# A change to a kernel

A Trainium2 kernel in Tile for eight cores. Each change is traced through the code before it is run; then its result is given, and at the end why.

## The inputs

From the reference program:

~~~python
kernel_name = 'mk_conv_seq_d2_conv_nchw256_8c2a18'
~~~

The reference program's inputs, by name, type and shape, before any split over the cores:

~~~text
x: bfloat16 [4, 256, 56, 56]
L0_conv_w1: bfloat16 [128, 256]
L0_conv_b1: bfloat16 [128]
L0_conv_g1: bfloat16 [128]
L0_conv_be1: bfloat16 [128]
L0_conv_w2: bfloat16 [128, 4, 3, 3]
L0_conv_b2: bfloat16 [128]
L0_conv_g2: bfloat16 [128]
L0_conv_be2: bfloat16 [128]
L0_conv_w3: bfloat16 [32, 256, 4]
L0_conv_b3: bfloat16 [32, 256]
L0_conv_g3: bfloat16 [32, 256]
L0_conv_be3: bfloat16 [32, 256]
L0_conv_g4: bfloat16 [256]
L0_conv_be4: bfloat16 [256]
L1_conv_Wq: bfloat16 [256, 256]
L1_conv_Wk: bfloat16 [256, 256]
L1_conv_Wv: bfloat16 [256, 256]
L1_conv_gamma: bfloat16 [1]
~~~

## The kernel

This version passes the check below.

~~~python
import ml_dtypes
import numpy as np
from concourse import bass, mybir
from concourse.libnrt import (
    PhysicalAddress,
    get_dma_mask_from_physical,
    logical_to_physical_core_id,
)
F32 = mybir.dt.float32
BF = mybir.dt.bfloat16
AF = mybir.ActivationFunctionType
OP = mybir.AluOpType
AX = mybir.AxisListType
ET = mybir.EngineType
GROUPS = [list(range(8))]
NPOS = 12544.0
NCH = 4
CW = 392
OWN = 1568
KEYS = 3136
MT = 25
EPS = 1e-5
def _on_act(pg, cb):
    return pg % 2 == cb % 2 or (pg, cb) in ((0, 3), (4, 1))
def _cb_order(pg):
    return (0, 1, 2, 3) if pg % 2 == 0 else (1, 0, 3, 2)
SHIFT = 5.75
DEN_MIN = 1e-30
DEN_MAX = 1e36
def input_shard_spec():
    return {"x": (("core_a", "core_b"), None, None, None)}
def _consts():
    k = np.arange(128)
    f = np.zeros((128, 187 + 32), np.float32)
    f[:, 0:128] = np.eye(128)
    f[:, 128:160] = k[:, None] // 4 == np.arange(32)[None, :]
    f[:, 160:168] = (k[:, None] // 4) % 8 == np.arange(8)[None, :]
    f[:, 168:172] = k[:, None] % 4 == np.arange(4)[None, :]
    def sel(n, scale):
        i = np.arange(8 * n)
        return (i[:, None] % n == np.arange(n)[None, :]) * np.asarray(scale, np.float32)[None, :]
    f[0:16, 172:174] = sel(2, [-1 / 8, 1 / 8])
    f[0:72, 174:183] = sel(9, [1 / NPOS] * 8 + [-1 / NPOS])
    f[0:32, 183:187] = sel(4, [-1 / 8, 1 / 8, -1 / 8, 1 / 8])
    for p in range(32):
        for cb in range(4):
            f[32 * cb:32 * cb + 32, 187 + p] = not _on_act(p // 4, cb)
    e = np.zeros((32, 5, 128), np.float32)
    for h in range(4):
        e[np.arange(32), h, 4 * np.arange(32) + h] = 1.0
    e[:, 4, :] = e[:, 0:4, :].sum(1)
    b = np.zeros((128, 128 + 128 + 512 + 640 + 32), np.float32)
    b[:, 0:128] = np.eye(128)
    b[:, 128:256] = k[:, None] // 4 == k[None, :] // 4
    for j in range(4):
        b[4 * (k // 4) + j, 256 + 128 * j + k] = 1.0
    b[:32, 768:1408] = e.reshape(32, 640)
    b[:, 1408:1440] = k[:, None] % 32 == np.arange(32)[None, :]
    m = np.zeros((2, 128, 2), np.float32)
    m[0, :, 1] = 1.0
    m[1, :, 0] = 1.0
    return f, b.astype(ml_dtypes.bfloat16), m
def _peer_sends(tc, cc, src, dst, sem):
    for arm in tc.SwitchCoreId([ET.Pool], n=128):
        me = arm.pa.phys
        pa = PhysicalAddress.from_phys(me ^ 1)
        cc.remote_dma(
            dst, src, remote_sem=sem, pid=pa.pnc, routing_id=pa.rid,
            dma_engine_mask=get_dma_mask_from_physical(me, me ^ 1),
        )
def kernel(tc, ins, outs):
    nc = tc.nc
    out = outs[0]
    x = ins["x"]
    cf, cb, cm = _consts()
    cf_d = nc.inline_tensor(cf, name="cf32")
    cb_d = nc.inline_tensor(cb, name="cbf16")
    cm_d = nc.inline_tensor(cm, name="cmask")
    half = nc.sync.partition_id() % 2
    with tc.tile_pool(name="main", bufs=1) as P:
        X = P.tile([128, 2, 28, 56], BF, name="X")
        XH = P.tile([128, 2, 2, 56], BF, name="XH")
        w1n = P.tile([128, 256], BF, name="w1n")
        CF = P.tile([128, 219], F32, name="CF")
        CB = P.tile([128, 1440], BF, name="CB")
        CM = P.tile([128, 2], F32, name="CM")
        w2n = P.tile([128, 36], BF, name="w2n")
        nc.scalar.dma_start(out=w1n[:], in_=ins["L0_conv_w1"][:, :])
        nc.scalar.dma_start(out=CB[:, 0:256], in_=cb_d[:, 0:256])
        for s in range(2):
            own = x[:, :, bass.ds(half * 28 + 14 * s, 14), :].rearrange("o (k p) h w -> p (o k) h w", p=128)
            nc.sync.dma_start(out=X[:, :, 14 * s:14 * s + 14, :], in_=own)
        nc.scalar.dma_start(out=CF[:], in_=cf_d[:, :])
        nc.scalar.dma_start(out=w2n[:], in_=ins["L0_conv_w2"][:, :, :, :].rearrange("k i a b -> k (i a b)"))
        for s in range(2):
            row = x[:, :, bass.ds(half * 27 + 28 * s, 1), :].rearrange("o (k p) h w -> p (o k) (h w)", p=128)
            nc.sync.dma_start(out=XH[:, :, s, :], in_=row)
        def vec(name, n, tag):
            t = P.tile([128, n], BF, name=tag + "b")
            nc.sync.dma_start(out=t[:], in_=ins[name][:].rearrange("(k p) -> p k", p=128))
            return t
        def widen(t, tag):
            f = P.tile(list(t.shape), F32, name=tag)
            nc.vector.tensor_copy(out=f[:], in_=t[:])
            return f
        bf = {n: vec("L0_conv_" + n, 1, n) for n in ("g1", "be1")}
        nc.sync.dma_start(out=CM[:], in_=cm_d[bass.ds(half, 1), :, :].rearrange("o p f -> p (o f)"))
        bf.update({n: vec("L0_conv_" + n, 1, n) for n in ("g2", "be2")})
        w3n = P.tile([32, 256, 4], BF, name="w3n")
        nc.scalar.dma_start(out=w3n[:], in_=ins["L0_conv_w3"][:, :, :])
        nc.scalar.dma_start(out=CB[:, 256:1440], in_=cb_d[:, 256:1440])
        g3n = P.tile([32, 2, 256], BF, name="g3n")
        nc.scalar.dma_start(out=g3n[:, 0, :], in_=ins["L0_conv_g3"][:, :])
        nc.scalar.dma_start(out=g3n[:, 1, :], in_=ins["L0_conv_be3"][:, :])
        bf.update({n: vec("L0_conv_" + n, 2, n) for n in ("g4", "be4")})
        Wn = P.tile([128, 3, 2, 256], BF, name="Wn")
        for i, n in enumerate(("L1_conv_Wq", "L1_conv_Wk", "L1_conv_Wv")):
            nc.sync.dma_start(out=Wn[:, i], in_=ins[n][:, :].rearrange("(k p) c -> p k c", p=128))
        gam = P.tile([128, 1], BF, name="gam")
        nc.sync.dma_start(out=gam[:], in_=ins["L1_conv_gamma"][:].unsqueeze(0).broadcast_to([128, 1]))
        idf = CF[:, 0:128]
        mask = CF[:, 128:160]
        mask8 = CF[:, 160:168]
        e4 = CF[:, 168:172]
        SEL = {2: CF[0:16, 172:174], 9: CF[0:72, 174:183], 4: CF[0:32, 183:187]}
        dmask = CF[:, 187:219]
        fold = CB[:, 1408:1440]
        idb = CB[:, 0:128]
        gsum = CB[:, 128:256]
        def pick(j):
            return CB[:, 256 + 128 * j:384 + 128 * j]
        def sel(h):
            return CB[0:32, 768 + h * 128:768 + (h + 1) * 128]
        Y1 = P.tile([128, 30, 58], BF, name="Y1")
        nc.gpsimd.memset(Y1[:, :, 0:58:57], 0.0)
        Y2 = P.tile([128, 13, 128], BF, name="Y2")
        Y2f = Y2[:].rearrange("p a b -> p (a b)")
        nc.gpsimd.memset(Y2[:, 12, :], 0.0)
        ones = P.tile([128, 128], BF, name="ones")
        nc.vector.memset(ones[:], 1.0)
        eps = P.tile([128, 1], F32, name="eps")
        nc.vector.memset(eps[:], EPS)
        nc.scalar.preload_act_table_set("natural_log_exp_and_others")
        def rsqrt(out, in_, scale=1.0):
            nc.scalar.activation(out=out, in_=in_, func=AF.Ln, bias=eps[:], scale=scale)
            nc.scalar.activation(out=out, in_=out, func=AF.Exp, scale=-0.5)
        def all_send(ps, stat, k, tag):
            tp = ps.tile([128, 512], F32, name="ps")
            nc.tensor.transpose(tp[0:k, 0:128], stat, idf)
            snd = P.tile([k, 128], F32, name="snd" + tag)
            rcv = P.tile([8 * k, 128], F32, name="rcv" + tag)
            nc.vector.tensor_copy(out=snd[:], in_=tp[0:k, 0:128])
            with tc.collective(replica_groups=GROUPS, shared_outs=[rcv[:]], sems=1) as cc:
                inc = cc.remote_dma_broadcast_einops(rcv[:], snd[:], remote_sem=cc.sems[0], repeat="R p f -> S (R p) f")
                cc.wait_inc(cc.sems[0], inc, acquire=[rcv[:]])
            return rcv
        def all_sum(ps, rcv, k, tag):
            o = ps.tile([128, 512], F32, name="ps")
            nc.tensor.matmul(o[:, 0:k], lhsT=rcv[:], rhs=SEL[k], start=True, stop=True)
            t = P.tile([128, k], F32, name="tot" + tag)
            nc.vector.tensor_copy(out=t[:], in_=o[:, 0:k])
            return t
        def bn_coeffs(t, g, be, w, tag, meanwhile=None):
            nv = P.tile([128, w], F32, name="nv" + tag)
            a = P.tile([128, w], F32, name="a" + tag)
            d = P.tile([128, w], F32, name="d" + tag)
            for i in range(w):
                nc.vector.scalar_tensor_tensor(out=nv[:, i:i + 1], in0=t[:, 2 * i:2 * i + 1], scalar=t[:, 2 * i:2 * i + 1], in1=t[:, 2 * i + 1:2 * i + 2], op0=OP.mult, op1=OP.subtract)
            rsqrt(a[:], nv[:], -1.0)
            if meanwhile:
                meanwhile()
            nc.vector.tensor_tensor(out=a[:], in0=a[:], in1=g[:], op=OP.mult)
            for i in range(w):
                nc.vector.scalar_tensor_tensor(out=d[:, i:i + 1], in0=a[:, i:i + 1], scalar=t[:, 2 * i:2 * i + 1], in1=be[:, i:i + 1], op0=OP.mult, op1=OP.add)
            return a, d
        def finish_stats(st, tag):
            mv = P.tile([128, 2], F32, name="mv" + tag)
            nc.vector.bn_aggr(out=mv[:], in_=st[:])
            nc.vector.scalar_tensor_tensor(out=mv[:, 1:2], in0=mv[:, 0:1], scalar=mv[:, 0:1], in1=mv[:, 1:2], op0=OP.mult, op1=OP.add)
            return mv
        def local_stats(parts, tag):
            st = P.tile([128, len(parts), 6], F32, name="st" + tag)
            for i, p in enumerate(parts):
                nc.vector.bn_stats(out=st[:, i, :], in_=p)
            return finish_stats(st, tag)
        def affine_relu(eng, out, in_, a, d):
            if eng is nc.scalar:
                nc.scalar.activation(out=out, in_=in_, func=AF.Relu, bias=d, scale=a)
            else:
                nc.vector.tensor_scalar(out=out, in0=in_, scalar1=a, scalar2=d, op0=OP.mult, op1=OP.add)
                nc.vector.tensor_scalar(out=out, in0=out, scalar1=0.0, scalar2=None, op0=OP.max)
        w1T = P.tile([128, 2, 128], BF, name="w1T")
        BD = P.tile([128, 9, 32, 4], BF, name="BD")
        w2T = P.tile([128, 9, 128], BF, name="w2T")
        W3T = P.tile([128, 256], BF, name="W3T")
        GW = P.tile([128, 256], F32, name="GW")
        WW = P.tile([128, 4, 256], BF, name="WW")
        be3T = P.tile([128, 2, 32], F32, name="be3T")
        mu0 = P.tile([128, 2], F32, name="mu0")
        WZ = P.tile([128, 4, 8, 128], F32, name="WZ")
        nc.vector.memset(WZ[:], 0.0)
        WZb = WZ[:].bitcast(BF)
        dT = P.tile([128, 2, 32], F32, name="dT")
        dZ = P.tile([128, 2, 4, 8], F32, name="dZ")
        ndZ = P.tile([128, 2, 4, 8], F32, name="ndZ")
        cst = P.tile([128, 2], F32, name="cst")
        WvT = P.tile([128, 2, 256], F32, name="WvT")
        BT = P.tile([128, 2, 256], BF, name="BT")
        nS = P.tile([128, 1], F32, name="nS")
        with (
            tc.psum_pool(name="psA", bufs=2) as ps,
            tc.psum_pool(name="psP", bufs=1) as psp,
            tc.psum_pool(name="psY", bufs=5) as psy,
            tc.manual_schedule(engines={ET.PE, ET.Activation, ET.DVE}),
        ):
            for t in range(9):
                nc.gpsimd.tensor_tensor(
                    out=BD[:, t], in0=w2n[:].rearrange("p (i t) -> p t i", t=9)[:, t:t + 1, :].broadcast_to([128, 32, 4]),
                    in1=mask.unsqueeze(2).broadcast_to([128, 32, 4]), op=OP.mult)
            tp = ps.tile([128, 1024], BF, name="ps")
            for k in range(2):
                nc.tensor.transpose(tp[:, k * 128:(k + 1) * 128], w1n[:, k * 128:(k + 1) * 128], idb)
            nc.vector.tensor_copy(out=w1T[:], in_=tp[:, 0:256].rearrange("p (a b) -> p a b", a=2))
            y1 = []
            for t in range(4):
                y = psy.tile([128, 512], F32, name="y")
                for k in range(2):
                    nc.tensor.matmul(y[:, 0:CW], lhsT=w1T[:, k, :], rhs=X[:, k, 7 * t:7 * t + 7, :].rearrange("p a b -> p (a b)"), start=(k == 0), stop=(k == 1))
                y1.append(y)
            yh = psy.tile([128, 512], F32, name="y")
            for k in range(2):
                nc.tensor.matmul(yh[:, 0:112], lhsT=w1T[:, k, :], rhs=XH[:, k, :, :].rearrange("p a b -> p (a b)"), start=(k == 0), stop=(k == 1))
            mv1 = local_stats([y[:, 0:CW] for y in y1], "1")
            rcv1 = all_send(ps, mv1[:], 2, "1")
            g1, be1 = widen(bf["g1"], "g1f"), widen(bf["be1"], "be1f")
            for t0, n in ((0, 8), (8, 1)):
                tp = psp.tile([128, 1024], BF, name="pp")
                for t in range(n):
                    nc.tensor.transpose(tp[:, t * 128:(t + 1) * 128], BD[:, t0 + t].rearrange("p a b -> p (a b)"), idb)
                nc.scalar.copy(out=w2T[:, t0:t0 + n, :], in_=tp[:, 0:n * 128].rearrange("p (a b) -> p a b", b=128))
            T1 = all_sum(ps, rcv1, 2, "1")
            w3p = psp.tile([128, 512], F32, name="pp")
            for h in range(4):
                nc.tensor.matmul(w3p[:, 0:256], lhsT=sel(h), rhs=w3n[:, :, h], start=(h == 0), stop=(h == 3))
            nc.tensor.matmul(w3p[:, 256:512], lhsT=sel(4), rhs=g3n[:, 0, :], start=True, stop=True)
            a1, d1 = bn_coeffs(T1, g1, be1, 1, "1", lambda: nc.vector.tensor_copy(out=W3T[:], in_=w3p[:, 0:256]))
            am = P.tile([128, 2], F32, name="am")
            dm = P.tile([128, 2], F32, name="dm")
            nc.gpsimd.tensor_scalar(out=am[:], in0=CM[:], scalar1=a1[:], scalar2=None, op0=OP.mult)
            nc.gpsimd.tensor_scalar(out=dm[:], in0=CM[:], scalar1=d1[:], scalar2=None, op0=OP.mult)
            def halo(s):
                affine_relu(nc.scalar, Y1[:, 29 * s, 1:57], yh[:, 56 * s:56 * s + 56], am[:, s:s + 1], dm[:, s:s + 1])
            for t in range(4):
                affine_relu(nc.vector if t % 2 else nc.scalar, Y1[:, 1 + 7 * t:8 + 7 * t, 1:57], y1[t][:, 0:CW].rearrange("p (a b) -> p a b", b=56), a1[:], d1[:])
                if t % 2 == 0:
                    halo(t // 2)
            nc.vector.tensor_tensor(out=GW[:], in0=w3p[:, 256:512], in1=W3T[:], op=OP.mult)
            zc = []
            st2 = P.tile([128, 4, 6], F32, name="st2")
            for t in range(4):
                z = psy.tile([128, 512], F32, name="y")
                for tap in range(9):
                    ky, kx = tap // 3, tap % 3
                    nc.tensor.matmul(z[:, 0:CW].rearrange("p (a b) -> p a b", b=56), lhsT=w2T[:, tap, :], rhs=Y1[:, 7 * t + ky:7 * t + ky + 7, kx:kx + 56], start=(tap == 0), stop=(tap == 8))
                zc.append(z)
                if t in (0, 1):
                    wj = psp.tile([128, 512], F32, name="pp")
                    for j in range(2):
                        nc.tensor.matmul(wj[:, 256 * j:256 * j + 256], lhsT=pick(2 * t + j), rhs=W3T[:], start=True, stop=True)
                if t == 2:
                    tp = psp.tile([128, 1024], BF, name="pp")
                    for i in range(2):
                        for k in range(2):
                            nc.tensor.transpose(tp[:, (2 * i + k) * 32:(2 * i + k) * 32 + 32], g3n[:, i, k * 128:(k + 1) * 128], idb[0:32, 0:32])
                nc.vector.bn_stats(out=st2[:, t, :], in_=z[:, 0:CW])
                if t in (0, 1):
                    nc.vector.tensor_tensor(out=WW[:, 2 * t:2 * t + 2, :], in0=wj[:].rearrange("p (a b) -> p a b", a=2), in1=W3T[:].unsqueeze(1).broadcast_to([128, 2, 256]), op=OP.mult)
                if t == 2:
                    mu = P.tile([128, 2, 32], F32, name="mu")
                    nc.vector.tensor_copy(out=be3T[:], in_=tp[:, 64:128].rearrange("p (k q) -> p k q", k=2))
                    nc.scalar.activation(out=mu[:], in_=tp[:, 0:64].rearrange("p (k q) -> p k q", k=2), func=AF.Abs, scale=0.8)
                    nc.vector.tensor_tensor(out=mu[:], in0=mu[:], in1=be3T[:], op=OP.add)
                    nc.vector.tensor_reduce(out=mu0[:], in_=mu[:], axis=AX.X, op=OP.add)
            mv2 = finish_stats(st2, "2")
            rcv2 = all_send(ps, mv2[:], 2, "2")
            g2, be2 = widen(bf["g2"], "g2f"), widen(bf["be2"], "be2f")
            g4, be4 = widen(bf["g4"], "g4f"), widen(bf["be4"], "be4f")
            gamf = widen(gam, "gamf")
            g4s = P.tile([128, 2], BF, name="g4s")
            nc.vector.tensor_tensor(out=g4s[:], in0=g4[:], in1=g4[:], op=OP.mult)
            T2 = all_sum(ps, rcv2, 2, "2")
            tp2 = psp.tile([128, 1024], BF, name="pp")
            for k in range(2):
                for m in range(2):
                    nc.tensor.transpose(tp2[:, m * 256 + k * 128:m * 256 + k * 128 + 128], Wn[:, 2, k, m * 128:(m + 1) * 128], idb)
            a2, d2 = bn_coeffs(T2, g2, be2, 1, "2")
            for t in range(4):
                affine_relu(nc.vector if t % 2 else nc.scalar, Y2f[:, CW * t:CW * t + CW], zc[t][:, 0:CW], a2[:], d2[:])
            YT = P.tile([128, 13, 129], BF, name="YT")
            nc.gpsimd.memset(YT[:], 1.0)
            gp = psy.tile([128, 512], F32, name="y")
            def gram(t0, n):
                for t in range(t0, t0 + n):
                    rows = 128 if t < 12 else 32
                    nc.tensor.matmul(gp[:, 0:129], lhsT=YT[0:rows, t, 0:128], rhs=YT[0:rows, t, :], start=(t == 0), stop=(t == 12))
            groups = ((0, 3), (3, 3), (6, 3), (9, 4))
            for i, (t0, n) in enumerate(groups):
                tp = ps.tile([128, 1024], BF, name="ps")
                for t in range(n):
                    nc.tensor.transpose(tp[:, t * 128:t * 128 + 128], Y2[:, t0 + t, :], idb)
                src = tp[:, 0:n * 128].rearrange("p (a b) -> p a b", b=128)
                if i % 2 == 0:
                    nc.scalar.copy(out=YT[:, t0:t0 + n, 0:128], in_=src)
                else:
                    nc.vector.tensor_copy(out=YT[:, t0:t0 + n, 0:128], in_=src)
                if i:
                    gram(*groups[i - 1])
            gram(*groups[-1])
            gm = P.tile([128, 32, 4], F32, name="gm")
            g9 = P.tile([128, 9], F32, name="g9")
            sh = P.tile([128, 1], BF, name="sh")
            nc.scalar.copy(out=sh[:], in_=gp[:, 128:129])
            mr = ps.tile([128, 512], F32, name="ps")
            for j in range(4):
                nc.tensor.matmul(mr[:, j:j + 1], lhsT=pick(j), rhs=sh[:], start=True, stop=True)
            nc.vector.tensor_tensor(out=gm[:], in0=gp[:, 0:128].rearrange("p (g j) -> p g j", j=4), in1=mask.unsqueeze(2).broadcast_to([128, 32, 4]), op=OP.mult)
            nc.vector.tensor_copy(out=g9[:, 8:9], in_=gp[:, 128:129])
            nc.vector.tensor_reduce(out=g9[:, 0:4], in_=gm[:].rearrange("p g j -> p j g"), axis=AX.X, op=OP.add)
            nc.vector.tensor_copy(out=g9[:, 4:8], in_=mr[:, 0:4])
            rcv3 = all_send(ps, g9[:], 9, "3")
            nc.vector.tensor_scalar(out=WvT[:], in0=tp2[:, 0:512].rearrange("p (a b) -> p a b", a=2), scalar1=gamf[:], scalar2=None, op0=OP.mult)
            bp = psp.tile([128, 512], F32, name="pp")
            for k in range(2):
                nc.tensor.matmul(bp[:, 0:256], lhsT=Wn[:, 0, k, 0:128], rhs=Wn[:, 1, k, :], start=(k == 0), stop=(k == 1))
            T9 = all_sum(ps, rcv3, 9, "3")
            for k in range(2):
                nc.tensor.matmul(bp[:, 256:512], lhsT=Wn[:, 0, k, 128:256], rhs=Wn[:, 1, k, :], start=(k == 0), stop=(k == 1))
            C4 = P.tile([128, 4], F32, name="C4")
            nc.vector.scalar_tensor_tensor(out=C4[:], in0=T9[:, 4:8], scalar=T9[:, 8:9], in1=T9[:, 0:4], op0=OP.mult, op1=OP.add)
            CG = P.tile([128, 4, 128], BF, name="CG")
            qm = ps.tile([128, 512], F32, name="ps")
            for j in range(4):
                if j == 1:
                    nc.scalar.activation(out=CG[:, j, :], in_=gsum, func=AF.Copy, scale=C4[:, j:j + 1])
                else:
                    nc.vector.tensor_scalar(out=CG[:, j, :], in0=gsum, scalar1=C4[:, j:j + 1], scalar2=None, op0=OP.mult)
            for n, j in enumerate((0, 2, 1, 3)):
                nc.tensor.matmul(qm[:, 0:256], lhsT=CG[:, j, :], rhs=WW[:, j, :], start=(n == 0), stop=(n == 3))
            MD = P.tile([128, 2, 32], BF, name="MD")
            nc.vector.tensor_scalar(out=MD[:, 0, :], in0=mask, scalar1=T9[:, 8:9], scalar2=None, op0=OP.mult)
            nc.vector.scalar_tensor_tensor(out=MD[:, 1, :], in0=mask, scalar=T9[:, 8:9], in1=MD[:, 0, :], op0=OP.mult, op1=OP.subtract)
            nc.vector.tensor_copy(out=BT[:], in_=bp[:].rearrange("p (a b) -> p a b", a=2))
            R3 = P.tile([128, 256], F32, name="R3")
            A3 = P.tile([128, 256], BF, name="A3")
            rsqrt(R3[:], qm[:, 0:256])
            nc.vector.tensor_tensor(out=A3[:], in0=R3[:], in1=GW[:], op=OP.mult)
            for q in range(8):
                o, i, m = WZb[0:32, 0, q, 0:128], A3[0:32, 0:128], mask8[0:32, q:q + 1]
                if q < 4:
                    nc.vector.tensor_scalar(out=o, in0=i, scalar1=m, scalar2=None, op0=OP.mult)
                else:
                    nc.scalar.activation(out=o, in_=i, func=AF.Copy, scale=m)
            dp = ps.tile([128, 512], F32, name="ps")
            for k in range(2):
                for i in range(2):
                    nc.tensor.matmul(dp[:, k * 32:k * 32 + 32], lhsT=A3[:, k * 128:(k + 1) * 128], rhs=MD[:, i, :], start=(i == 0), stop=(i == 1))
            nc.vector.tensor_tensor(out=dT[:], in0=be3T[:], in1=dp[:, 0:64].rearrange("p (k q) -> p k q", k=2), op=OP.add)
            for h in range(4):
                for cb in range(4):
                    o = dZ[32 * h:32 * h + 32, :, cb, :]
                    i = dT[32 * cb:32 * cb + 32].rearrange("p k (g h) -> p k g h", h=4)[:, :, :, h]
                    if cb % 2:
                        nc.vector.tensor_copy(out=o, in_=i)
                    else:
                        nc.scalar.copy(out=o, in_=i)
            nc.vector.tensor_scalar(out=ndZ[:], in0=dZ[:], scalar1=-1.0, scalar2=None, op0=OP.mult)
            for cc in range(2):
                for g in range(4):
                    if (cc, g) != (0, 0):
                        nc.gpsimd.tensor_tensor(
                            out=WZb[32 * g:32 * g + 32, g, :, 128 * cc:128 * cc + 128], in0=A3[32 * g:32 * g + 32, 128 * cc:128 * cc + 128].unsqueeze(1).broadcast_to([32, 8, 128]),
                            in1=mask8[32 * g:32 * g + 32, :].unsqueeze(2).broadcast_to([32, 8, 128]), op=OP.mult)
            dsel = P.tile([128, 2, 32], F32, name="dsel")
            nc.gpsimd.tensor_tensor(out=dsel[:], in0=dT[:], in1=dmask.unsqueeze(1).broadcast_to([128, 2, 32]), op=OP.mult)
        SQ = P.tile([128, 2, 256], BF, name="SQ")
        nc.gpsimd.tensor_tensor(out=SQ[:], in0=BT[:], in1=BT[:], op=OP.mult)
        RC = P.tile([128, NCH, 8, CW], F32, name="RC")
        zt = P.tile([128, CW], F32, name="zt")
        nc.gpsimd.tensor_scalar(out=zt[:], in0=WZb[:, 3, 6:8, :].rearrange("p a b -> p (a b)")[:, 0:CW], scalar1=0.0, scalar2=None, op0=OP.mult)
        for j in range(NCH):
            nc.sync.dma_start(out=RC[:, j], in_=zt[:].unsqueeze(1).broadcast_to([128, 8, CW]))
        V = P.tile([128, 2, OWN], BF, name="V")
        VP = P.tile([128, 2, OWN], BF, name="VP")
        vs = P.tile([128, 2, 2, 2], F32, name="vs")
        units = [(hf, cc, pg, cb) for hf in range(2) for cc in range(2) for pg in range(8) for cb in _cb_order(pg)]
        with (
            tc.psum_pool(name="psZ", bufs=3) as psz,
            tc.psum_pool(name="psS", bufs=1) as pss,
            tc.sbuf_pool(name="relu", bufs=12) as RP,
            tc.sbuf_pool(name="accp", bufs=5) as AP_,
            tc.manual_schedule(engines={ET.PE, ET.Activation, ET.DVE}),
        ):
            saccs, chain, todo, left, closing = {}, {}, [], {}, []
            def two(ap):
                return ap.rearrange("p (a b) -> p a b", a=2)
            def sums(limit):
                batch = [t for t in todo if t[0] <= limit]
                batch = [t for t in batch if t[1] == batch[0][1]][:4] if batch else []
                for t in batch:
                    todo.remove(t)
                for j in range(2):
                    for _, q, cb, r in batch:
                        if q not in saccs:
                            saccs[q] = pss.tile([128, 2, 512], F32, name="sacc")
                            for c in range(4):
                                left[q, c, 0] = left[q, c, 1] = 0
                        nc.tensor.matmul(saccs[q][32 * cb:32 * cb + 32, j, 0:CW], lhsT=fold, rhs=r[:, j * CW:(j + 1) * CW], start=(left[q, cb, j] == 0), stop=(left[q, cb, j] == total[cb] - 1), tile_position=(0, 32 * cb))
                        left[q, cb, j] += 1
            total = {cb: sum(_on_act(pg, cb) for pg in range(8)) + 1 - (cb % 2 == 0) for cb in range(4)}
            def close(q):
                hf, cc = q
                vv = V[:, cc, 784 * hf:784 * hf + 784]
                xin = X[:, cc, 14 * hf:14 * hf + 14, :].rearrange("p a b -> p (a b)")
                nc.vector.scalar_tensor_tensor(out=two(vv), in0=saccs[q][:, :, 0:CW], scalar=cst[:, cc:cc + 1], in1=two(xin), op0=OP.add, op1=OP.add, accum_out=vs[:, cc, 0, hf:hf + 1])
                sq = RP.tile([128, 784], BF, name="r")
                nc.scalar.activation(out=sq[:], in_=vv, func=AF.Square, accum_out=vs[:, cc, 1, hf:hf + 1])
            for u, (hf, cc, pg, cb) in enumerate(units):
                q = (hf, cc)
                z = psz.tile([128, 2, 512], F32, name="z")
                for j in range(2):
                    for h in range(4):
                        p = 4 * pg + h
                        nc.tensor.matmul(z[32 * h:32 * h + 32, j, 0:CW], lhsT=WZb[:, p // 8, p % 8, 128 * cc + 32 * cb:128 * cc + 32 * cb + 32], rhs=Y2f[:, 784 * hf + j * CW:784 * hf + (j + 1) * CW], start=True, stop=True, tile_position=(0, 32 * h))
                if _on_act(pg, cb):
                    r = RP.tile([128, 784], BF, name="r")
                    nc.scalar.activation(out=two(r[:]), in_=z[:, :, 0:CW], func=AF.Relu, bias=dZ[:, cc, cb, pg:pg + 1], scale=1.0)
                    if cb % 2 == 0 and pg == 0:
                        chain[q, cb] = r
                    else:
                        todo.append((u, q, cb, r))
                else:
                    last = not any(not _on_act(g, cb) for g in range(pg + 1, 8))
                    prev = chain.get((q, cb))
                    acc = RP.tile([128, 784], BF, name="r") if last else prev if prev is not None and prev.dtype == F32 else AP_.tile([128, 784], F32, name="acc")
                    nd = ndZ[:, cc, cb, pg:pg + 1]
                    if prev is not None:
                        nc.vector.scalar_tensor_tensor(out=two(acc[:]), in0=z[:, :, 0:CW], scalar=nd, in1=two(prev[:]), op0=OP.max, op1=OP.add)
                    else:
                        nc.vector.tensor_scalar(out=two(acc[:]), in0=z[:, :, 0:CW], scalar1=nd, scalar2=None, op0=OP.max)
                    chain[q, cb] = acc
                    if last:
                        todo.append((u, q, cb, acc))
                if u == 8:
                    dsum = P.tile([128, 2], F32, name="dsum")
                    nc.vector.tensor_reduce(out=dsum[:], in_=dsel[:], axis=AX.X, op=OP.add)
                    nc.vector.scalar_tensor_tensor(out=cst[:], in0=mu0[:], scalar=-0.5, in1=dsum[:], op0=OP.mult, op1=OP.add)
                if len([t for t in todo if t[0] <= u - 3]) >= 4 or (todo and todo[0][1] != q and todo[0][0] <= u - 3):
                    sums(u - 3)
                    for q2 in list(saccs):
                        if q2 not in closing and all(left[q2, c, 1] == total[c] for c in range(4)):
                            closing.append(q2)
                            close(q2)
            while todo:
                sums(len(units))
            close((1, 1))
        VT = P.tile([128, MT, 256], BF, name="VT")
        VX = P.tile([128, 2, 64], BF, name="VX")
        def key_tile(t, k):
            if t < 12:
                return V[:, k, 128 * t:128 * t + 128]
            if t < 24:
                return VP[:, k, 128 * t - 1504:128 * t - 1376]
            return VX[:, k, :]
        a4 = d4 = None
        with tc.collective(replica_groups=GROUPS, shared_outs=[VP[:]], sems=1, alternate_barrier_sems=True) as cc:
            _peer_sends(tc, cc, V[:], VP[:], cc.sems[0])
            cc.wait_inc(cc.sems[0], 16, acquire=[VP[:]])
        X1 = P.tile([128, 2, OWN], BF, name="X1")
        Gq = P.tile([128, 2, OWN], BF, name="Gq")
        Rs = P.tile([128, 2, OWN], F32, name="Rs")
        Wo = P.tile([128, 2, 256], BF, name="Wo")
        with tc.psum_pool(name="psB", bufs=4) as ps:
            mv4 = P.tile([128, 2, 2], F32, name="mv4")
            nc.vector.tensor_reduce(out=mv4[:], in_=vs[:], axis=AX.X, op=OP.add)
            nc.vector.tensor_scalar(out=mv4[:], in0=mv4[:], scalar1=1.0 / OWN, scalar2=None, op0=OP.mult)
            rcv4 = all_send(ps, mv4[:].rearrange("p a b -> p (a b)"), 4, "4")
            sp = ps.tile([128, 512], F32, name="ps")
            for m in range(2):
                for k in range(2):
                    nc.tensor.matmul(sp[:, m:m + 1], lhsT=SQ[:, k, m * 128:(m + 1) * 128], rhs=g4s[:, k:k + 1], start=(k == 0), stop=(k == 1))
            sg = P.tile([128, 2], BF, name="sg")
            nc.vector.tensor_tensor(out=sg[:], in0=g4s[:], in1=sp[:, 0:2], op=OP.mult)
            sp2 = ps.tile([128, 512], F32, name="ps")
            for k in range(2):
                nc.tensor.matmul(sp2[:, 0:1], lhsT=ones[:], rhs=sg[:, k:k + 1], start=(k == 0), stop=(k == 1))
            nc.scalar.activation(out=nS[:], in_=sp2[:, 0:1], func=AF.Ln, bias=eps[:], scale=SHIFT * SHIFT)
            nc.scalar.activation(out=nS[:], in_=nS[:], func=AF.Exp, scale=0.5)
            nc.vector.tensor_scalar(out=nS[:], in0=nS[:], scalar1=-1.0, scalar2=None, op0=OP.mult)
            T4 = all_sum(ps, rcv4, 4, "4")
            a4, d4 = bn_coeffs(T4, g4, be4, 2, "4")
            for k in range(2):
                nc.vector.tensor_copy(out=VX[:, k, 0:32], in_=V[:, k, OWN - 32:])
                nc.vector.tensor_copy(out=VX[:, k, 32:64], in_=VP[:, k, 0:32])
            for t in range(MT):
                tp = ps.tile([128, 1024], BF, name="tp")
                rows = 64 if t == MT - 1 else 128
                for k in range(2):
                    nc.tensor.transpose(tp[0:rows, k * 128:(k + 1) * 128], key_tile(t, k), idb)
                eng = nc.vector if t % 2 else nc.scalar
                (eng.tensor_copy if t % 2 else eng.copy)(out=VT[0:rows, t, :], in_=tp[0:rows, 0:256])
            for k in range(2):
                nc.vector.tensor_scalar(out=X1[:, k, :], in0=V[:, k, :], scalar1=a4[:, k:k + 1], scalar2=d4[:, k:k + 1], op0=OP.mult, op1=OP.add)
                nc.vector.tensor_scalar(out=Wo[:, k, :], in0=WvT[:, k, :], scalar1=a4[:, k:k + 1], scalar2=None, op0=OP.mult)
            cp = ps.tile([128, 512], F32, name="ps")
            for m in range(2):
                for k in range(2):
                    nc.tensor.matmul(cp[:, m:m + 1], lhsT=WvT[:, k, m * 128:(m + 1) * 128], rhs=d4[:, k:k + 1], start=(k == 0), stop=(k == 1))
            co = P.tile([128, 2], F32, name="co")
            nc.vector.tensor_copy(out=co[:], in_=cp[:, 0:2])
            for j in range(NCH):
                for m in range(2):
                    q = ps.tile([128, 512], F32, name="ps")
                    for k in range(2):
                        nc.tensor.matmul(q[:, 0:CW], lhsT=BT[:, k, m * 128:(m + 1) * 128], rhs=X1[:, k, j * CW:(j + 1) * CW], start=(k == 0), stop=(k == 1))
                    nc.scalar.activation(out=Gq[:, m, j * CW:(j + 1) * CW], in_=q[:, 0:CW], func=AF.Copy, scale=a4[:, m:m + 1])
            for k in range(2):
                nc.vector.tensor_scalar(out=Rs[:, k, :], in0=X1[:, k, :], scalar1=co[:, k:k + 1], scalar2=None, op0=OP.add)
        OT = P.tile([128, NCH, 2, CW], BF, name="OT")
        RCb = RC[:].bitcast(BF)
        DR = P.tile([1, NCH, 2], F32, name="DR")
        def normalize(j, U, da, psm, DN, fast):
            c0 = j * CW
            db = DN.tile([128, 2, CW], BF, name="db")
            nc.vector.tensor_scalar(out=db[:], in0=da[:], scalar1=1e-36, scalar2=None, op0=OP.max)
            dn = psm.tile([128, 512], F32, name="mm")
            for i in range(2):
                nc.tensor.matmul(dn[:, 0:CW], lhsT=ones[:], rhs=db[:, i, :], start=(i == 0), stop=(i == 1))
            rd = DN.tile([128, CW], F32, name="rd")
            nc.vector.reciprocal(out=rd[:], in_=dn[:, 0:CW])
            un = DN.tile([128, 2, CW], BF, name="un")
            nc.vector.tensor_tensor(out=un[:], in0=U[:, :, 0:CW], in1=rd[:].unsqueeze(1).broadcast_to([128, 2, CW]), op=OP.mult)
            for m in range(2):
                o = psm.tile([128, 512], F32, name="mm")
                for k in range(2):
                    nc.tensor.matmul(o[:, 0:CW], lhsT=Wo[:, k, m * 128:(m + 1) * 128], rhs=un[:, k, :], start=(k == 0), stop=(k == 1))
                nc.vector.tensor_tensor(out=OT[:, j, m, :], in0=o[:, 0:CW], in1=Rs[:, m, c0:c0 + CW], op=OP.add)
            if fast:
                nc.vector.tensor_reduce(out=DR[:, j, 0:1], in_=dn[0:1, 0:CW], axis=AX.X, op=OP.max)
                nc.vector.tensor_reduce(out=DR[:, j, 1:2], in_=dn[0:1, 0:CW], axis=AX.X, op=OP.min)
        def attend(j, pse, psu, psm, PT, DN, NR=None, row1=None):
            c0 = j * CW
            U = psu.tile([128, 2, 512], F32, name="U")
            da = DN.tile([128, 2, CW], F32, name="da")
            for t2 in range(13):
                e = pse.tile([128, 2, 512], F32, name="e")
                pt = PT.tile([128, 2, CW], BF, name="pt")
                ts = [t for t in (2 * t2, 2 * t2 + 1) if t < MT]
                for i, t in enumerate(ts):
                    n_rows = min(128, KEYS - 128 * t)
                    for k in range(2):
                        nc.tensor.matmul(e[0:n_rows, i, 0:CW], lhsT=key_tile(t, k), rhs=Gq[:, k, c0:c0 + CW], start=(k == 0), stop=(k == 1 and NR is None))
                    if NR is not None:
                        nc.tensor.matmul(e[0:n_rows, i, 0:CW], lhsT=row1[:, 0:n_rows], rhs=NR[:], start=False, stop=True)
                w = len(ts)
                rows = min(128, KEYS - 128 * ts[-1])
                if NR is None:
                    nc.scalar.activation(out=pt[0:rows, 0:w, :], in_=e[0:rows, 0:w, 0:CW], func=AF.Exp, bias=nS[0:rows, :])
                else:
                    nc.scalar.activation(out=pt[0:rows, 0:w, :], in_=e[0:rows, 0:w, 0:CW], func=AF.Exp)
                if t2 == 0:
                    nc.vector.tensor_copy(out=da[:], in_=pt[:])
                else:
                    nc.vector.tensor_tensor(out=da[0:rows, 0:w, :], in0=da[0:rows, 0:w, :], in1=pt[0:rows, 0:w, :], op=OP.add)
                for i, t in enumerate(ts):
                    n_rows = min(128, KEYS - 128 * t)
                    for m in range(2):
                        nc.tensor.matmul(U[:, m, 0:CW], lhsT=VT[0:n_rows, t, m * 128:(m + 1) * 128], rhs=pt[0:n_rows, i, :], start=(t == 0), stop=(t == MT - 1))
            return U, da
        def store(j, r):
            b, hh = r // 2, r % 2
            dst = out[b:b + 1, :, 28 * hh + 7 * j:28 * hh + 7 * j + 7, :].rearrange("o (k p) h w -> p (o k) (h w)", p=128)
            nc.sync.dma_start(out=dst, in_=RCb[:, j, r, :].rearrange("p (a b) -> p a b", a=2))
        with (
            tc.psum_pool(name="psE", bufs=2) as pse,
            tc.psum_pool(name="psU", bufs=1) as psu,
            tc.psum_pool(name="psM", bufs=2) as psm,
            tc.sbuf_pool(name="pt", bufs=4) as PT,
            tc.sbuf_pool(name="dn", bufs=2) as DN,
            tc.collective(replica_groups=GROUPS, shared_outs=[RC[:]], sems=NCH, alternate_barrier_sems=True) as cc,
        ):
            for j in range(NCH):
                U, da = attend(j, pse, psu, psm, PT, DN)
                normalize(j, U, da, psm, DN, True)
                for arm in tc.SwitchCoreId([ET.Pool], n=256):
                    r = arm.logical % 8
                    me = int(arm) % 128
                    to = logical_to_physical_core_id(arm.logical - r, arm.node_id_4, trn_type="TRN2")
                    pa = PhysicalAddress.from_phys(to)
                    cc.remote_dma(
                        RCb[:, j, r, :], OT[:, j].rearrange("p a b -> p (a b)"), remote_sem=cc.sems[j],
                        pid=pa.pnc, routing_id=pa.rid, dma_engine_mask=get_dma_mask_from_physical(me, to))
                    if r == 0:
                        cc.wait_inc(cc.sems[j], 4 * 16 + 4 * 8, acquire=[RC[:, j]])
        for j in range(NCH):
            for r in range(8):
                store(j, r)
        fs = P.tile([1, 8], F32, name="fs")
        fr = P.tile([1, 8, 8], F32, name="fr")
        f2 = P.tile([1, 2], F32, name="f2")
        fi = P.tile([1, 1], mybir.dt.int32, name="fi")
        nc.vector.memset(fs[:], 0.0)
        nc.vector.tensor_reduce(out=f2[:, 0:1], in_=DR[:, :, 0], axis=AX.X, op=OP.max)
        nc.vector.tensor_reduce(out=f2[:, 1:2], in_=DR[:, :, 1], axis=AX.X, op=OP.min)
        nc.vector.tensor_scalar(out=fs[:, 0:1], in0=f2[:, 0:1], scalar1=DEN_MAX, scalar2=None, op0=OP.is_gt)
        nc.vector.tensor_scalar(out=fs[:, 1:2], in0=f2[:, 1:2], scalar1=DEN_MIN, scalar2=None, op0=OP.is_lt)
        with tc.collective(replica_groups=GROUPS, shared_outs=[fr[:]], sems=1) as cc:
            inc = cc.remote_dma_broadcast_einops(fr[:], fs[:], remote_sem=cc.sems[0], repeat="R p f -> S p R f")
            cc.wait_inc(cc.sems[0], inc, acquire=[fr[:]])
        fm = P.tile([1, 1], F32, name="fm")
        nc.vector.tensor_reduce(out=fm[:], in_=fr[:], axis=AX.XY, op=OP.max)
        nc.vector.tensor_copy(out=fi[:], in_=fm[:])
        redo = nc.values_load(fi[0:1, 0:1])
        with tc.If(redo != 0):
            row1 = P.tile([128, 128], BF, name="row1")
            nc.vector.memset(row1[:], 0.0)
            nc.vector.memset(row1[0:1, :], 1.0)
            def keys(k, lo, n):
                parts = []
                if lo < OWN:
                    parts.append((V[:, k, lo:min(lo + n, OWN)], 0))
                if lo + n > OWN:
                    s = max(lo, OWN)
                    parts.append((VP[:, k, s - OWN:lo + n - OWN], s - lo))
                return parts
            with (
                tc.psum_pool(name="psE2", bufs=2) as pse,
                tc.psum_pool(name="psU2", bufs=1) as psu,
                tc.psum_pool(name="psM2", bufs=2) as psm,
                tc.sbuf_pool(name="pt2", bufs=2) as PT,
                tc.sbuf_pool(name="dn2", bufs=1) as DN,
                tc.collective(replica_groups=GROUPS, shared_outs=[RC[:]], sems=NCH) as cc,
            ):
                for j in range(NCH):
                    NR = DN.tile([128, CW], BF, name="NR")
                    nc.gpsimd.memset(NR[:], 0.0)
                    for i in range(4):
                        q0 = j * CW + 98 * i
                        mx = DN.tile([98, 8], F32, name="mx")
                        for m in range(7):
                            e = psm.tile([128, 512], F32, name="mm")
                            for ki, part in [(k, pt) for two in zip(keys(0, 448 * m, 448), keys(1, 448 * m, 448)) for k, pt in enumerate(two)]:
                                src, o = part
                                n = src.shape[-1]
                                nc.tensor.matmul(e[0:98, o:o + n], lhsT=Gq[:, ki, q0:q0 + 98], rhs=src, start=(ki == 0), stop=(ki == 1))
                            nc.vector.tensor_reduce(out=mx[:, m:m + 1], in_=e[0:98, 0:448], axis=AX.X, op=OP.max)
                        nc.vector.tensor_reduce(out=mx[:, 7:8], in_=mx[:, 0:7], axis=AX.X, op=OP.max)
                        tp = psm.tile([128, 512], F32, name="mm")
                        nc.tensor.transpose(tp[0:1, 0:98], mx[:, 7:8], idf[0:98, 0:98])
                        nc.vector.tensor_scalar(out=NR[0:1, 98 * i:98 * i + 98], in0=tp[0:1, 0:98], scalar1=-1.0, scalar2=None, op0=OP.mult)
                    U, da = attend(j, pse, psu, psm, PT, DN, NR, row1)
                    normalize(j, U, da, psm, DN, False)
                    inc = cc.remote_dma_broadcast_einops(
                        RCb[:, j], OT[:, j].rearrange("p a b -> p (a b)"), remote_sem=cc.sems[j], repeat="R p f -> S p R f")
                    cc.wait_inc(cc.sems[j], inc, acquire=[RC[:, j]])
            for j in range(NCH):
                for r in range(8):
                    store(j, r)
~~~

## The check

Each version is built for the chip and then run in the instruction-level simulator with its race detector on. The run must end, and the outputs must be finite and agree with the reference within bounds. A version can fail by a data race, a semaphore race, a deadlock, NaN or inf, wrong values, a read of memory that it has not written, or a refusal by the build. The simulator fills memory that was never written with NaN and refuses most reads of bytes that still belong to an earlier tile. Tile gives a tile its slot at its first write; tiles of one tag take their slots in the order in which the code first writes them, while other ready work may be reordered; a deadlock over slots is found when the kernel is built.

## Change 1, to the kernel above

~~~diff
--- before.py
+++ after.py
@@ -392,9 +392,21 @@
         V = P.tile([128, 2, OWN], BF, name="V")
         VP = P.tile([128, 2, OWN], BF, name="VP")
         vs = P.tile([128, 2, 2, 2], F32, name="vs")
-        units = [(hf, cc, pg, cb) for hf in range(2) for cc in range(2) for pg in range(8) for cb in _cb_order(pg)]
+        work = {True: [], False: []}
+        for hf in range(2):
+            for cc in range(2):
+                for pg in range(8):
+                    for cb in _cb_order(pg):
+                        work[_on_act(pg, cb)] += [(hf, cc, pg, cb, j) for j in ((0,) if _on_act(pg, cb) else (0, 1))]
+        order, spent, seen = [], {True: 0, False: 400}, {True: 0, False: 0}
+        while seen[True] < len(work[True]) or seen[False] < len(work[False]):
+            act = seen[False] == len(work[False]) or (seen[True] < len(work[True]) and spent[True] <= spent[False])
+            order.append((act, seen[act]) + work[act][seen[act]])
+            spent[act] += 798 if act else 533 + (946 if seen[act] % 28 == 27 else 0)
+            seen[act] += 1
         with (
-            tc.psum_pool(name="psZ", bufs=3) as psz,
+            tc.psum_pool(name="psZA", bufs=2) as psa,
+            tc.psum_pool(name="psZD", bufs=2) as psd,
             tc.psum_pool(name="psS", bufs=1) as pss,
             tc.sbuf_pool(name="relu", bufs=12) as RP,
             tc.sbuf_pool(name="accp", bufs=5) as AP_,
@@ -403,9 +415,11 @@
             saccs, chain, todo, left, closing = {}, {}, [], {}, []
             def two(ap):
                 return ap.rearrange("p (a b) -> p a b", a=2)
-            def sums(limit):
-                batch = [t for t in todo if t[0] <= limit]
-                batch = [t for t in batch if t[1] == batch[0][1]][:4] if batch else []
+            def ready(t):
+                return t[0][1] + 2 < done[t[0][0]]
+            def sums(drain=False):
+                batch = [t for t in todo if t[1] == quarters[len(closing)] and (drain or ready(t))]
+                batch = [t for n, t in enumerate(batch) if t[2] not in [b[2] for b in batch[:n]]]
                 for t in batch:
                     todo.remove(t)
                 for j in range(2):
@@ -424,45 +438,55 @@
                 nc.vector.scalar_tensor_tensor(out=two(vv), in0=saccs[q][:, :, 0:CW], scalar=cst[:, cc:cc + 1], in1=two(xin), op0=OP.add, op1=OP.add, accum_out=vs[:, cc, 0, hf:hf + 1])
                 sq = RP.tile([128, 784], BF, name="r")
                 nc.scalar.activation(out=sq[:], in_=vv, func=AF.Square, accum_out=vs[:, cc, 1, hf:hf + 1])
-            for u, (hf, cc, pg, cb) in enumerate(units):
+            done = {True: 0, False: 0}
+            quarters = [(hf, cc) for hf in range(2) for cc in range(2)]
+            def finish():
+                q = quarters[len(closing)]
+                if q in saccs and all(left[q, c, 1] == total[c] for c in range(4)):
+                    closing.append(q)
+                    close(q)
+            for act, n, hf, cc, pg, cb, j in order:
                 q = (hf, cc)
-                z = psz.tile([128, 2, 512], F32, name="z")
-                for j in range(2):
+                z = (psa.tile([128, 2, 512], F32, name="za") if act else psd.tile([128, 1, 512], F32, name="zd"))
+                for jj in range(2 if act else 1):
+                    c0 = 784 * hf + (j + jj) * CW
                     for h in range(4):
                         p = 4 * pg + h
-                        nc.tensor.matmul(z[32 * h:32 * h + 32, j, 0:CW], lhsT=WZb[:, p // 8, p % 8, 128 * cc + 32 * cb:128 * cc + 32 * cb + 32], rhs=Y2f[:, 784 * hf + j * CW:784 * hf + (j + 1) * CW], start=True, stop=True, tile_position=(0, 32 * h))
-                if _on_act(pg, cb):
+                        nc.tensor.matmul(z[32 * h:32 * h + 32, jj, 0:CW], lhsT=WZb[:, p // 8, p % 8, 128 * cc + 32 * cb:128 * cc + 32 * cb + 32], rhs=Y2f[:, c0:c0 + CW], start=True, stop=True, tile_position=(0, 32 * h))
+                done[act] += 1
+                if act:
                     r = RP.tile([128, 784], BF, name="r")
                     nc.scalar.activation(out=two(r[:]), in_=z[:, :, 0:CW], func=AF.Relu, bias=dZ[:, cc, cb, pg:pg + 1], scale=1.0)
                     if cb % 2 == 0 and pg == 0:
                         chain[q, cb] = r
                     else:
-                        todo.append((u, q, cb, r))
+                        todo.append(((act, n), q, cb, r))
                 else:
                     last = not any(not _on_act(g, cb) for g in range(pg + 1, 8))
-                    prev = chain.get((q, cb))
-                    acc = RP.tile([128, 784], BF, name="r") if last else prev if prev is not None and prev.dtype == F32 else AP_.tile([128, 784], F32, name="acc")
+                    if j == 0:
+                        prev = chain.get((q, cb))
+                        acc = RP.tile([128, 784], BF, name="r") if last else prev if prev is not None and prev.dtype == F32 else AP_.tile([128, 784], F32, name="acc")
+                        chain[q, cb] = acc
                     nd = ndZ[:, cc, cb, pg:pg + 1]
+                    cols = slice(j * CW, (j + 1) * CW)
                     if prev is not None:
-                        nc.vector.scalar_tensor_tensor(out=two(acc[:]), in0=z[:, :, 0:CW], scalar=nd, in1=two(prev[:]), op0=OP.max, op1=OP.add)
+                        nc.vector.scalar_tensor_tensor(out=acc[:, cols], in0=z[:, 0, 0:CW], scalar=nd, in1=prev[:, cols], op0=OP.max, op1=OP.add)
                     else:
-                        nc.vector.tensor_scalar(out=two(acc[:]), in0=z[:, :, 0:CW], scalar1=nd, scalar2=None, op0=OP.max)
-                    chain[q, cb] = acc
-                    if last:
-                        todo.append((u, q, cb, acc))
-                if u == 8:
-                    dsum = P.tile([128, 2], F32, name="dsum")
-                    nc.vector.tensor_reduce(out=dsum[:], in_=dsel[:], axis=AX.X, op=OP.add)
-                    nc.vector.scalar_tensor_tensor(out=cst[:], in0=mu0[:], scalar=-0.5, in1=dsum[:], op0=OP.mult, op1=OP.add)
-                if len([t for t in todo if t[0] <= u - 3]) >= 4 or (todo and todo[0][1] != q and todo[0][0] <= u - 3):
-                    sums(u - 3)
-                    for q2 in list(saccs):
-                        if q2 not in closing and all(left[q2, c, 1] == total[c] for c in range(4)):
-                            closing.append(q2)
-                            close(q2)
+                        nc.vector.tensor_scalar(out=acc[:, cols], in0=z[:, 0, 0:CW], scalar1=nd, scalar2=None, op0=OP.max)
+                    if last and j == 1:
+                        todo.append(((act, n), q, cb, acc))
+                    if n == 20:
+                        dsum = P.tile([128, 2], F32, name="dsum")
+                        nc.vector.tensor_reduce(out=dsum[:], in_=dsel[:], axis=AX.X, op=OP.add)
+                        nc.vector.scalar_tensor_tensor(out=cst[:], in0=mu0[:], scalar=-0.5, in1=dsum[:], op0=OP.mult, op1=OP.add)
+                cur = quarters[len(closing)]
+                now = [t for t in todo if t[1] == cur and ready(t)]
+                if len({t[2] for t in now}) == 4 or len(now) >= 5 or (now and q != cur and len(now) == sum(total.values()) - sum(left.get((cur, c, 1), 0) for c in range(4))):
+                    sums()
+                finish()
             while todo:
-                sums(len(units))
-            close((1, 1))
+                sums(True)
+                finish()
         VT = P.tile([128, MT, 256], BF, name="VT")
         VX = P.tile([128, 2, 64], BF, name="VX")
         def key_tile(t, k):
~~~

### Trace

1. Hunks in order.
 - `work`/`order`: two lists (ACT units, DVE half-units) merged by an estimated clock.
 - Pools: `psz` (3 slots of 2 banks) becomes `psa` (2 slots of 2 banks) and `psd` (2 slots of 1 bank). `pss`, `RP` (12) and `AP_` (5) stay.
 - `ready`/`sums`: only the quarter `quarters[len(closing)]` is folded, with at most one tile per `cb` in a batch.
 - `finish`: closes one quarter.
 - Main loop: DVE units run as column halves `j` 0 and 1 with `prev`/`acc` carried over; `cst` is computed at DVE index 20; the drain changes.

2. PSUM banks. `psa` takes 2 x 2 = 4, `psd` takes 2 x 1 = 2 (512 fp32 is 2 KiB), and `pss` takes 1 x 2 = 2. The sum is 8, exactly what the Trainium skill's PSUM page gives per partition. `psA`, `psP` and `psY` belong to an earlier `with` that has ended. SBUF pools are unchanged.

3. Work counts. `_on_act` is true for 16 + 2 = 18 of the 32 units in a quarter, so there are 14 DVE units, or 28 halves, which agrees with `seen[act] % 28 == 27`. `total` is 4, 6, 4, 6. For cb 0: ACT pg 0,2,4,6, with pg 0 going to `chain`, gives 3, plus one final acc = 4. For cb 1: ACT pg 1,3,4,5,7 = 5, plus one = 6. cb 2 and cb 3 match likewise, 20 in all.

4. Can a DVE unit run before its chain seed exists? Estimated start times are A_a = 798a and D_d = 400 + 533d + 946 for each finished quarter. The list starts A0(0), D0(400), A1(798), D1(933), D2(1466). D2 is (pg 1, cb 0) and needs A0; D4 (2532) is cb 2 and needs A1. An ACT quarter lasts 14364 and a DVE quarter 15870, so ACT's lead only grows: in the last quarter the ACT seed starts at 43092 and the DVE list at 48010. Seeds always come first.

5. Are `prev` and `acc` right at j = 1? They are set under `if j == 0:`. The next DVE item is always the same unit's j = 1, and the ACT arm assigns only `r`, never `prev` or `acc`. For cb 1, pg 0, `prev` is None in both halves, so both take `tensor_scalar`. With a final RP acc, `prev` stays the F32 tile. `cols` covers 0:392 and 392:784, all of 784, and `todo.append` waits for `last and j == 1`, so both halves are written before the fold reads them.

6. Matmul columns. ACT has j = 0, jj = 0,1, hence `c0` = 784hf and 784hf+392. DVE has jj = 0 and j = 0,1, giving the same columns into `z[..., 0, 0:CW]`. The weight slice is unchanged. Each DVE instruction has one PSUM tensor input (`z`); `prev` and `nd` are SBUF.

7. `AP_` slots. Four F32 chains live in a quarter. The cb 1 and 3 chains end at D20..D23, cb 0 and 2 at D24..D27. The next quarter's first acc is at D28, after them on DVE. Five suffice.

8. Could `RP` with 12 slots run out, now that ACT runs into the next quarter while only the open one is folded? An `r` is freed in program order at its fold (or, for a seed, at its two DVE reads). In quarter 0, sums fire at A8 (five ready, all four cb), A12 (five), A15 (five), A17 (all four); at most 9 live there. A16, A17 and the finals L1, L3, L0, L2 remain. L0 becomes ready at D27 and L2 at D29.

9. Worst crossing, quarter 2 to 3. A16 and A17 are written at 41496 and 42294; L1, L3, L0, L2 at 42800, 43866, 44932, 45998. Next-quarter ACT tiles arrive at 43092, 43890, 44688, 45486, 46284. Live tiles after 46284: 6 + 5 = 11. At D27 (46531) the ready set is A16, L1, A17, L3, L0 = 5, so `len(now) >= 5` fires and folds A16, A17, L0, leaving 8. Two more ACT tiles at 47082 and 47880 make 10. At D29 (48543) L2 is ready, `now` is L1, L3, L2 = the remaining 3 with `q != cur`, all folded; then `close` takes one for `sq`. The peak, 11, is below 12.

10. Last quarter. The seeds of 43092 and 43890 are held until D3 and D5 (49609, 50675). At A8 (49476) local tiles A0..A8 make 9, and all four cb are ready, so 4 leave. Later it falls as in step 8. A16 and A17 never become ready (no ACT unit follows) and stay with the four finals: 6 live until the drain.

11. Does the drain end, and can `quarters[len(closing)]` go out of range? The first `sums(True)` folds A16(1), A17(3), L0, L2; `finish` sees cb 1 and 3 short. The second folds L1 and L3, then `finish` closes (1,1). `todo` is empty, so no index 4 is used. Within the main loop quarter 3 cannot close, since A16 and A17 are unready.

12. Accumulator. `start=(left[q, cb, j] == 0)` clears bank j in quadrant cb only, since `tile_position=(0, 32 * cb)` and the output is 32 partitions. The skill's PSUM page measures that as bank x quadrant, so the four groups in a bank are independent. `stop` falls at total-1. A new `sacc` is first written only after `closing.append` and `close`, whose DVE read precedes it in program order.

13. Deadlock over z slots. The write of unit n+2 on either list waits for the reader of unit n, written earlier. Folds follow their producers. Every z slot wait therefore points backward in program order, and, with the slot counts of steps 7 to 10 and the order of step 12, the manual order of the three engines forms no cycle.

14. `cst` is written at D20 (11060), before the first `close` at 16803; `dsel`, `mu0` and `dZ` come from the earlier block. `hf`, `cc`, `pg`, `cb` were loop locals before too, and the consts `cb` was already consumed by `cb_d`.

15. Weighing. No fault survives. The riskiest new access is the `RP` allocation while ACT leads by several units; 11 of 12 slots, with the `len(now) >= 5` line freeing three, closes it. The forecast is a pass.

Verdict before the run: it passes the check (chance of passing: 88 in 100).

### Result

The version passed the check.

## Why change 1 passed

A near version deadlocked:

~~~text
concourse.bass_interp.DeadlockException: Deadlock detected!
Tile r_1829 (needed by I-1830, InstActivation from kernel.py::459) is waiting for a slot of tag 'r' (without tag= or offset=, a tile's tag is its name) of pool 'relu' (bufs=12); all of that tag's slots are held by r_1609, r_1632, r_1697, r_1720, r_1735, r_1746, r_1759, r_1770, r_1787, r_1794, r_1811, r_1818.
Tile za_1848 (needed by I-1849, InstMatmult from kernel.py::455) is waiting for a slot of tag 'za' (without tag= or offset=, a tile's tag is its name) of pool 'psZA' (bufs=2); all of that tag's slots are held by za_1820, za_1837.
[cut]
~~~

From that version to this one:

~~~diff
--- before.py
+++ after.py
@@ -482,5 +482,5 @@
                 cur = quarters[len(closing)]
                 now = [t for t in todo if t[1] == cur and ready(t)]
-                if len({t[2] for t in now}) == 4 or (now and q != cur and len(now) == sum(total.values()) - sum(left.get((cur, c, 1), 0) for c in range(4))):
+                if len({t[2] for t in now}) == 4 or len(now) >= 5 or (now and q != cur and len(now) == sum(total.values()) - sum(left.get((cur, c, 1), 0) for c in range(4))):
                     sums()
                 finish()
~~~

The weak place is tag `r` of pool `relu`, 12 slots, where the end of quarter (1, 0) meets early ACT tiles of (1, 1). By the costs in `order`, ACT has emitted five tiles of the last quarter by 46284, while A16, A17 and the four DVE finals of the open one still wait: 11 slots. At D27 the ready tiles are A16, A17, L1, L3 and L0, only cb 1, 3 and 0. `len(now) >= 5` folds three, so 8 remain; two more ACT tiles make 10, and D29 empties the quarter.

The near version lacks that test. Its folds at A8, A13 and A17 leave A12 and A13 too. Those two, A16, A17, four finals and four early ACT tiles fill 12 slots. The fifth early tile is the `r_1829` of the message; its tile `za_1820` stays held and the next ACT unit holds `za_1837`, so the matmul group of the ACT unit after that, `za_1848`, cannot be written. The PE queue stops there, ahead of the D29 fold that would free slots. The ids bear this out: an ACT unit takes 11 and a DVE half without a new accumulator 6, so D27 stands between `r_1829` and `za_1837`, and `za_1848` follows with no DVE half between, as the starts 46284, 46531, 47082 and 47880 (before D28 at 48010) give.

The rule, from the message and the code: the work that frees a slot must not stand, on an in-order engine, behind an instruction that itself waits, directly or through others, for that slot.

The trace in hindsight. The forecast was right. Step 9 decided it: the 11-slot peak at 46284 and the `len(now) >= 5` firing at D27 both recount, as do the 8 and 10 after it. Step 8's fold points at A8, A12, A15 and A17 and its peak of 9 also hold. The times are the cost estimates inside `order`, which fix emission order exactly, so nothing rests on a guess. The result settles the drain of step 11 and the slot order of step 13 for the build and simulator; the chip was not run.

To carry over. When a change lets one engine's work list run ahead while consumers are emitted by a readiness test, count live tiles per tag at the widest crossing, and check that the freeing instruction precedes any stalled one on its own engine's queue.
